# A change to a kernel

A Trainium2 kernel in raw Bass. Each change is traced through the code before it is run; then its result is given, and at the end why.

## The inputs

The reference program's inputs, by name, type and shape:

~~~text
L0_attn_x: float32 [1, 2048, 512]
L0_attn_w_qkv: float32 [512, 1536]
L0_attn_w_out: float32 [512, 512]
L0_attn_q_gain: float32 [16]
L0_ffn_gate_w: float32 [512, 8]
L0_ffn_w_gate: float32 [8, 512, 352]
L0_ffn_w_up: float32 [8, 512, 352]
L0_ffn_w_down: float32 [8, 352, 512]
L0_ffn_sw_gate: float32 [512, 704]
L0_ffn_sw_up: float32 [512, 704]
L0_ffn_sw_down: float32 [704, 512]
~~~

## The kernel

This version passes the check below. Parts that the changes do not touch are left out, as marked.

~~~python
from contextlib import ExitStack
import numpy as np
import concourse.bass as bass
import concourse.mybir as mybir
F32 = mybir.dt.float32
F32R = mybir.dt.float32r
BF16 = mybir.dt.bfloat16
I32 = mybir.dt.int32
U32 = mybir.dt.uint32
ALU = mybir.AluOpType
ACT = mybir.ActivationFunctionType
AX = mybir.AxisListType.X
P = 128
T, D = 2048, 512
NT, KC = T // P, D // P
HEADS, HD = 16, 32
HG = 4
NG = HEADS // HG
CH = 512
NC, TPC = T // CH, CH // P
E, TOPK, FH, FS = 8, 2, 352, 704
MAX_TILES = TOPK * T // P + E - 1
UNIT_EPS, LN_EPS = 1e-6, 1e-5
MASKED = -1.0e30
RSQRT_GUESS = float(0x5F3759DF)
EXP_SAFE = 80.0
STEP_AT = [0, 4, 12, 24, 40]
SLOTS = STEP_AT[-1]
PROJECT_AT = {(2, 0): 0, (2, 1): 1, (2, 2): 3, (2, 3): 4,
# ... lines 30 to 48 stand in the diff
    return min(n for n in range(STEP_AT[i], STEP_AT[i + 1]) if n not in DIRECT)
def work_at(table, slot, g):
    for (c, part), at in table.items():
        if isinstance(g, int) and g == 0 and c in (1, 2) and at < 4 and table is not NORMALISE_AT:
            at = LATE_AT.get((table is TURN_AT, c, part), at)
        ahead = c < 2 and slot >= STEP_AT[3]
        if at == slot and (not isinstance(g, int) or g + ahead < NG):
            yield g + ahead, c, part
def step_of(slot):
    i = max(n for n in range(NC) if STEP_AT[n] <= slot)
    return i, slot - STEP_AT[i]
def build(nc, x, w_qkv, w_out, q_gain, gate_w, w_gate, w_up, w_down, sw_gate, sw_up, sw_down,
          rope_cos, rope_sin, numbers, out):
    with ExitStack() as ctx:
        def sem(name):
            return ctx.enter_context(nc.semaphore(name))
        BASE = -(-nc.sbuf_base // 32) * 32
        TOP = 229344
        def at(name, offset, shape, dt):
            size = int(np.prod(shape[1:])) * (2 if dt == BF16 else 4)
            assert BASE + offset + size <= TOP, (name, offset, size)
            return nc.alloc_sbuf_tensor_at(name, shape, dt, offset=BASE + offset)
        xT_h = at("xT_h", 0, [P, KC, T], F32R)
        xT_l = at("xT_l", 32768, [P, KC, T], F32R)
        k_stack = at("k_stack", 65536, [P, HG, T], F32R)
        q_stack = at("q_stack", 98304, [P, 2, HG, CH], F32R)
        v_sb = at("v_sb", 114688, [P, NT, P], F32)
        wqkv_h = at("wqkv_h", 122880, [P, KC, 3 * P], F32R)
        wqkv_l = at("wqkv_l", 129024, [P, KC, 3 * P], F32R)
        probs = at("probs", 135168, [P, 4, HG, CH], F32)
        x_in = at("x_in", 135168, [P, 4, D], F32)
        key_sum = at("key_sum", 167936, [P, HG, CH], F32)
        qk = at("qk", 176128, [P, 2, TPC, HG, HD], F32)
# ... lines 82 to 88 stand in the diff
        sin = at("sin", 204800, [P, NC, TPC, HD // 2], F32)
        ident = at("ident", 208896, [P, P], F32)
        ident_r = at("ident_r", 206848, [P, P], F32R)
        ident_b = at("ident_b", 209408, [P, P], BF16)
        mask_b = at("mask_b", 209664, [P, P], BF16)
        ones = at("ones", 209920, [P, HD], F32)
# ... lines 95 to 97 left out
        sq_sum = at("sq_sum", 210208, [P, 2, TPC, HG], F32)
        inv_norm = at("inv_norm", 210464, [P, 2, TPC, HG], F32)
        newton = at("newton", 210592, [P, 2, TPC, HG], F32)
        shift_now = at("shift_now", 212128, [P, 2], F32)
        inv_col = at("inv_col", 210720, [P, CH // 32], F32)
        scores = ctx.enter_context(nc.psum_tensor("scores", [P, 2, 2, CH], F32))
# ... lines 104 to 109 stand in the diff
        x_loaded = [sem(f"x_loaded{n}") for n in range(4)]
        x_turned, xT_high, xT_low = sem("x_turned"), sem("xT_high"), sem("xT_low")
        w_loaded, w_high, w_low = sem("w_loaded"), sem("w_high"), sem("w_low")
        qkv_done, qkv_copied = sem("qkv_done"), sem("qkv_copied")
# ... lines 114 to 121 stand in the diff
        y_copied, y_ready = sem("y_copied"), sem("y_ready")
        y_stored = [sem(f"y_stored{n}") for n in range(2)]
        x1T_h = at("x1T_h", 0, [P, KC, T], F32R)
        x1T_l = at("x1T_l", 32768, [P, KC, T], F32R)
        x1 = at("x1", 65536, [P, NT, D], F32)
        x_res = at("x_res", 193536, [P, 4, D], F32)
        rows = at("rows", 106496, [P, 4, D], F32)
        y_raw = at("y_raw", 114688, [P, 4, NG, P], F32)
        wo_l = at("wo_l", 122880, [P, NG, D], F32R)
# ... lines 131 to 138 left out
        GATE, UP, DOWN = 0, 2 * KC * FH, 4 * KC * FH
# ... lines 140 to 145 left out
        stage = at("stage", 201728, [P, 2, D], F32)
# ... lines 147 to 155 left out
        before = at("before", R0 + 4096, [P, 2, NT, E], F32)
# ... lines 157 to 163 left out
        tiles_of = at("tiles_of", 206240, [P, E], F32)
# ... lines 165 to 232 left out
        RAW_AT = [0, KC * FH, 2 * KC * FH]
# ... lines 234 to 253 left out
        def load_y(sp, t):
            sp.dma_start(y_of(t), y_dram[:, :, t * P:(t + 1) * P].rearrange("g p t -> p g t")).then_inc(y_loaded[t % 4], 16)
            sp.dma_start(x_of(t), x_rows[t * P:(t + 1) * P, :]).then_inc(y_loaded[t % 4], 16)
        def load_piece(sp, lot, piece):
# ... lines 258 to 261 left out
            src, to = weights_of(lot)[piece], raw[:, RAW_AT[piece]:]
            if piece < 2:
                sp.dma_start(to[:, 0:KC * FH].rearrange("p (k n) -> p k n", k=KC), src.rearrange("(k p) n -> p k n", p=P)).then_inc(ffn_loaded[piece], 16)
            else:
                sp.dma_start(to[:, 0:2 * D].rearrange("p (k n) -> p k n", k=2), src[0:2 * P].rearrange("(k p) n -> p k n", p=P)).then_inc(ffn_loaded[piece], 16)
                sp.dma_start(to[0:FH - 2 * P, 2 * D:3 * D], src[2 * P:FH]).then_inc(ffn_loaded[piece], 16)
        def tail_sync(sp):
            sp.wait_ge(pv_done, SLOTS * NG)
            for n in range(2):
                sp.wait_ge(y_stored[n], 16 * NC * NG // 2)
            for t in range(TPC, NT):
# ... lines 273 to 277 left out
                if t == 2 * TPC - 1:
                    sp.wait_ge(sums_done, len(ADDING) * NG)
# ... lines 280 to 283 left out
            def store_half(t):
                sp.wait_ge(down_read, t + 1)
                sp.dma_start(half_dram[t * P:(t + 1) * P, :], stage[:, t % 2]).then_inc(half_stored[t % 2], 16)
# ... lines 287 to 314 left out
        def tail_tensor(pe):
            pe.wait_ge(wo_high, 2)
            pe.wait_ge(wo_low, 2)
            for t in range(NT):
# ... lines 319 to 322 left out
                for m, (ys, ws) in enumerate(((y_h, wo_h), (y_l, wo_h), (y_h, wo_l))):
                    for g in range(NG):
                        mm = nc.tensor.matmul(z_ps[t % 2], ys[:, t % 2, g, :], ws[:, g, :],
                                              start=(m == 0 and g == 0), stop=(m == 2 and g == NG - 1))
                mm.then_inc(projected, 1)
# ... lines 328 to 356 left out
        def pe_tile(pe, j, half, odd):
# ... lines 358 to 367 left out
            if has_last(j):
# ... lines 369 to 371 left out
                for k, (k0, kn) in enumerate(HC):
                    mm = nc.tensor.transpose(ht_ps[0:kn, k * P:(k + 1) * P], hidden[:, k0:k0 + kn], ident[:])
# ... lines 374 to 380 left out
        def pe_tile_down(pe, j):
# ... lines 382 to 386 left out
            for m, (hs, low) in enumerate(((ht_h, 0), (ht_l, 0), (ht_h, 1))):
                for k, (k0, kn) in enumerate(HC):
                    mm = nc.tensor.matmul(out_tile[:], hs[0:kn, k, :], moving(slot_before, DOWN + (low * 3 + k) * D, D, kn),
                                          start=(m == 0 and k == 0), stop=(m == 2 and k == 2))
            mm.then_inc(tile_done, 1)
        def tile_product(to, slot, first):
            for m, (xs, low) in enumerate(((xt_h, 0), (xt_l, 0), (xt_h, 1))):
                for k in range(KC):
                    mm = nc.tensor.matmul(to[:, 0:FH], xs[:, k, :], moving(slot, first + (low * KC + k) * FH, FH),
                                          start=(m == 0 and k == 0), stop=(m == 2 and k == KC - 1))
            return mm
        def turn_x_tile(pe, i, half, odd):
# ... lines 399 to 406 left out
            for k in range(KC):
                mm = nc.tensor.transpose(xt_ps[:, k * P:(k + 1) * P], x_tile[:, odd, k * P:(k + 1) * P], ident[:])
            mm.then_inc(xs_turned, 1)
        def pe_turn_x1(pe, s):
# ... lines 411 to 413 left out
            for k in range(KC):
                mm = nc.tensor.transpose(x1T_ps[s % 2][:, k * P:(k + 1) * P], x1[:, s, k * P:(k + 1) * P], ident[:])
            mm.then_inc(x1_turned, 1)
        def pe_logits(pe, s):
# ... lines 418 to 420 left out
            for m, (xs, n) in enumerate(((x1T_h, 2 * E), (x1T_l, E))):
                for k in range(KC):
                    mm = nc.tensor.matmul(logits_ps[:, first:first + n], xs[:, k, s * P:(s + 1) * P], gw_split[:, k, 0:n],
                                          start=(m == 0 and k == 0), stop=(m == 1 and k == KC - 1))
            mm.then_inc(logits_done, 1)
        def moving(slot, first, n, rows_=P):
            return ffn_w[0:rows_, bass.ds(slot, 1), first:first + n].rearrange("p a n -> p (a n)")
        def pe_shared(pe, half):
# ... lines 429 to 434 left out
            for c in range(NC + 1):
                for hc, (h0, hn) in enumerate(HC):
                    b = half * NC + c
                    if c < NC:
# ... lines 439 to 441 left out
                        for which, at_ in enumerate((GATE, UP)):
                            for m, (xs, low) in enumerate(((x1T_h, 0), (x1T_l, 0), (x1T_h, 1))):
                                for k in range(KC):
                                    mm = nc.tensor.matmul(scores[0:hn, which, n % 2, :], stationary(slot, at_, low, k, h0, hn),
# ... lines 446 to 469 left out
                    if hc == 0 and c:
# ... lines 471 to 473 left out
                        for tt in range(TPC):
# ... lines 475 to 477 left out
                            for m, (hs, low) in enumerate(((hid_h, 0), (hid_l, 0), (hid_h, 1))):
                                for k, (k0, kn) in enumerate(HC):
                                    first = DOWN + (low * 3 + k) * D
                                    mm = nc.tensor.matmul(bank[n % 2][:], hs[0:kn, k, tt * P:(tt + 1) * P], ffn_w[0:kn, slot, first:first + D],
# ... lines 482 to 519 left out
        def act_tile(act, j, half, odd):
# ... lines 521 to 525 left out
            if has_last(j):
# ... lines 527 to 530 left out
                nc.scalar.copy(ht_h[0:FH - 2 * P, 2], ht_ps[0:FH - 2 * P, 2 * P:3 * P]).then_inc(ht_high, 1)
            if has_next(j):
                act_split_x(act, j + 1, 1 - odd)
            if has_last(j):
# ... lines 535 to 540 left out
                nc.scalar.copy(y_tile[:, 1 - odd], out_tile[:]).then_inc(tile_copied, 1)
                act.wait_ge(tile_copied, j)
                act.dma_start(ys_dram[bass.ds((j - 1) * P, P), :], y_tile[:, 1 - odd]).then_inc(ys_stored[1 - odd], 16)
        def act_norm(act, c, src, done, tiles=TPC):
            act.wait_ge(ln_ready, c + 1 if done is x1_ready else NC + c + 1)
# ... lines 546 to 551 left out
        def act_shared(act, half):
            for c in range(NC):
                b = half * NC + c
                for hc, (h0, hn) in enumerate(HC):
# ... lines 556 to 567 left out
                    nc.scalar.copy(hid_h[0:hn, hc], silu[0:hn, n % 2]).then_inc(hid_high, 1)
# ... lines 569 to 578 left out
        def layernorm(n, c):
# ... lines 580 to 582 left out
            nc.vector.tensor_scalar(var_eps[:], moments[:, :, 1], LN_EPS, None, ALU.add).then_inc(ln_steps, 1)
# ... lines 584 to 596 left out
        def tail_vector(dve):
            for t in range(NT + 2):
                if t < NT:
# ... lines 600 to 604 left out
                    nc.vector.tensor_tensor(rows[:, t % 4], z_ps[t % 2], x_of(t), ALU.add).then_inc(res_added, 1)
                    dve.wait_ge(res_added, t + 1)
                    nc.vector.bn_stats(stats[:, t % TPC], rows[:, t % 4]).then_inc(ln_steps, 1)
# ... lines 608 to 625 left out
            for i in range(TPC // 2, TPC):
                t = NT - TPC + i
                nc.vector.tensor_scalar(x1[:, t], x1[:, t], moments[:, i, 0:1], rstd[:, i:i + 1],
                                        ALU.subtract, ALU.mult).then_inc(last_ready, 1)
        def dve_split_x(dve, i):
            dve.wait_ge(xt_high, i + 1)
            nc.vector.tensor_tensor(xt_l[:], xt_ps.rearrange("p (k n) -> p k n", k=KC), xt_h[:].bitcast(F32),
                                    ALU.subtract).then_inc(xt_low, 1)
        def dve_tile(dve, j, half, odd):
            if has_last(j):
# ... lines 636 to 638 left out
                nc.vector.tensor_tensor(ht_l[0:FH - 2 * P, 2], ht_ps[0:FH - 2 * P, 2 * P:3 * P],
                                        ht_h[0:FH - 2 * P, 2].bitcast(F32), ALU.subtract).then_inc(ht_low, 1)
# ... lines 641 to 652 left out
        def dve_x1T(dve, s):
            dve.wait_ge(x1T_high, s + 1)
            nc.vector.tensor_tensor(x1T_l[:, :, s * P:(s + 1) * P],
                                    x1T_ps[s % 2].rearrange("p (k n) -> p k n", k=KC),
                                    x1T_h[:, :, s * P:(s + 1) * P].bitcast(F32), ALU.subtract).then_inc(x1T_low, 1)
        def dve_shared(dve, half):
            for c in range(NC):
                b = half * NC + c
                for hc, (h0, hn) in enumerate(HC):
# ... lines 662 to 667 left out
                    nc.vector.tensor_tensor(hid_l[0:hn, hc], silu[0:hn, n % 2], hid_h[0:hn, hc].bitcast(F32), ALU.subtract).then_inc(hid_low, 1)
# ... lines 669 to 679 left out
                for tt in range(TPC):
                    n = 4 * b + tt
                    dve.wait_ge(down_done, n + 1)
                    if half == 0:
                        if n >= 2:
                            dve.wait_ge(half_stored[n % 2], 16 * (n // 2))
                        nc.vector.tensor_copy(stage[:, n % 2], bank[n % 2][:]).then_inc(down_read, 1)
                    else:
                        t = n - NT
                        nc.vector.tensor_tensor(x1[:, t], bank[n % 2][:], x1[:, t], ALU.add).then_inc(down_read, 1)
                        dve.wait_ge(down_read, n + 1)
                        nc.vector.bn_stats(stats[:, tt], x1[:, t]).then_inc(ln_steps, 1)
        def add_extras(dve, t):
            dve.wait_ge(gathered[t % 4], 32 * (t // 4 + 1))
            dve.wait_ge(half_added, t + 1)
            for k in range(TOPK):
                nc.vector.scalar_tensor_tensor(x1[:, t], extra[:, t % 4, 1 + k], weight[:, k, t:t + 1], x1[:, t],
                                               ALU.mult, ALU.add).then_inc(extras_added, 1)
# ... lines 698 to 702 left out
        step = [0]
        def done(inst):
            inst.then_inc(router_steps, 1)
            step[0] += 1
            nc.vector.wait_ge(router_steps, step[0])
        def router(dve, part):
            ve = nc.vector
# ... lines 710 to 720 left out
            elif part == 1:
# ... lines 722 to 726 left out
                for k in range(TOPK):
                    done(ve.tensor_tensor(chosen[:, k], tile_numbers[:, 0:E].unsqueeze(1).broadcast_to(wide),
                                          top_float[:, :, k:k + 1].broadcast_to(wide), ALU.is_equal))
                done(ve.tensor_tensor(chosen_b[:], chosen[:, 0], chosen[:, 1], ALU.add))
                assert step[0] == CHOSEN_STEPS
            elif part == 2:
                dve.wait_ge(counted, 1)
                done(ve.tensor_copy(total[:], counts_ps[:, NT * E:2 * NT * E].rearrange("p (t e) -> p t e", e=E)))
                src = total[:]
                for n, far in enumerate((1, 2, 4, 8)):
                    to = before[:, n % 2]
                    done(ve.tensor_copy(to[:, 0:far], src[:, 0:far]))
# ... lines 739 to 745 stand in the diff
                src = tiles_of[:]
                for n, far in enumerate((1, 2, 4)):
                    to = tile_end[:, n % 2]
                    done(ve.tensor_copy(to[:, 0:far], src[:, 0:far]))
                    done(ve.tensor_tensor(to[:, far:E], src[:, far:E], src[:, 0:E - far], ALU.add))
                    src = to
                done(ve.tensor_tensor(tile_start[:], src, tiles_of[:], ALU.subtract))
                done(ve.scalar_tensor_tensor(place[:], tile_start[:].unsqueeze(1).broadcast_to(wide), float(P), before[:, 0], ALU.mult, ALU.add))
                done(ve.tensor_tensor(place[:], place[:], counts_ps[:, 0:NT * E].rearrange("p (t e) -> p t e", e=E), ALU.add))
                for k in range(TOPK):
                    done(ve.tensor_tensor(product[:], chosen[:, k], place[:], ALU.mult))
# ... lines 757 to 778 left out
        def split_piece(pool, lot, piece):
# ... lines 780 to 782 left out
            for src, (high, low) in areas:
                one = ones[0:src.shape[0], 0:1].broadcast_to(list(src.shape))
                last = nc.gpsimd.tensor_tensor(high, src, one, ALU.mult)
            last.then_inc(ffn_high, 1)
            pool.wait_ge(ffn_high, m + 1)
            for src, (high, low) in areas:
                last = nc.gpsimd.tensor_tensor(low, src, high.bitcast(F32), ALU.subtract)
# ... lines 790 to 795 stand in the diff
            nc.gpsimd.tensor_tensor(wo_l[:], wo_raw[:], wo_h[:].bitcast(F32), ALU.subtract).then_inc(wo_low, 1)
            nc.gpsimd.tensor_tensor(gw_split[:, :, E:2 * E], gw_raw[:], gw_split[:, :, 0:E].bitcast(F32), ALU.subtract).then_inc(wo_low, 1)
        def tail_gpsimd(pool):
            for t in range(NT):
# ... lines 800 to 802 left out
                nc.gpsimd.tensor_tensor(y_l[:, t % 2], y_of(t), y_h[:, t % 2].bitcast(F32), ALU.subtract).then_inc(y_low, 1)
# ... lines 804 to 828 left out
            for t in range(NT):
# ... lines 830 to 835 left out
                nc.gpsimd.tensor_tensor(x1[:, t], x1[:, t], extra[:, t % 4, 0], ALU.add).then_inc(half_added, 1)
        x_rows = x.rearrange("b s d -> (b s) d")
        block = ctx.enter_context(nc.Block())
        def later(g):
            return not isinstance(g, int) or g > 0
# ... lines 841 to 857 left out
        def _(sp):
            for t in range(NT):
# ... lines 860 to 862 left out
                if t == 3:
                    load_w(sp, 0)
                    sp.dma_start(tile_numbers[:], numbers.rearrange("(a h) -> a h", a=1).broadcast_to([P, MAX_TILES])).then_inc(numbers_loaded, 16)
                    for to, of in ((cos, rope_cos), (sin, rope_sin)):
                        for c in range(NC):
                            sp.dma_start(to[:, c], of[c * CH:(c + 1) * CH, :].rearrange("(t p) f -> p t f", p=P)).then_inc(tables_loaded, 16)
# ... lines 869 to 890 stand in the diff
        def pe_project(g, c, tt):
            n = 4 * (NC * g + c) + tt
            if tt == 0 and c == 0:
                nc.tensor.wait_ge(w_high, g + 1)
            if later(g) or c or tt:
                nc.tensor.wait_ge(qkv_copied, n)
            tok = slice((TPC * c + tt) * P, (TPC * c + tt + 1) * P)
            for m, (xs, ws) in enumerate(((xT_h, wqkv_h), (xT_l, wqkv_h), (xT_h, wqkv_l))):
                if tt == 0 and c == 0 and m == 2:
                    nc.tensor.wait_ge(w_low, g + 1)
                for k in range(KC):
# ... lines 902 to 927 stand in the diff
                    nc.tensor.wait_ge(exp_done, 2 * n + p - 1)
                for hh in range(2):
                    h = 2 * p + hh
                    diagonal = j >= TPC * i
                    mm = nc.tensor.matmul(scores[:, p, hh, lo:CH], k_stack[0:3 * HD, h, j * P:(j + 1) * P],
                                          q_stack[0:3 * HD, i % 2, h, lo:CH], start=True, stop=not diagonal)
                    if diagonal:
                        mm = nc.tensor.matmul(scores[:, p, hh, lo:lo + P], ident_b[:], mask_b[:],
                                              start=False, stop=True)
                mm.then_inc(scores_ready, 1)
        def pe_values(g, slot):
            i, j = step_of(slot)
            n, step = SLOTS * g + slot, NC * g + i
# ... lines 941 to 943 left out
            if j == 0 and (later(g) or i):
                nc.tensor.wait_ge(y_copied, step)
            lo = max(0, (j - TPC * i) * P)
            last = TPC * (i + 1) - 1
            if slot in DIRECT:
                first = min(DIRECT & set(range(STEP_AT[i], STEP_AT[i + 1]))) == slot
                if first and (later(g) or i):
                    nc.tensor.wait_ge(sums_read, step)
# ... lines 952 to 954 left out
            for h in range(HG):
                mm = nc.tensor.matmul(y_ps[HD * h:HD * (h + 1), lo:CH],
                                      v_sb[:, j, HD * h:HD * (h + 1)], probs[:, slot % 4, h, lo:CH],
                                      start=(j == 0), stop=(j == last))
            mm.then_inc(pv_done, 1)
        def pe_sums(g, i):
            nc.tensor.wait_ge(sum_dve, added(g, STEP_AT[i + 1] - 1))
            nc.tensor.wait_ge(sum_pool, added(g, STEP_AT[i + 1] - 1))
            for h in range(HG):
                mm = nc.tensor.matmul(sums_ps[HD * h:HD * (h + 1), :], ones[:], key_sum[:, h, :], start=False, stop=False)
            mm.then_inc(sums_done, 1)
        @block.tensor
        def _(pe):
            pe.wait_ge(consts_ready, 1)
            for t in range(NT):
# ... lines 970 to 972 left out
                for k in range(KC):
                    mm = nc.tensor.transpose(scores[:, (t % 4) // 2, t % 2, k * P:(k + 1) * P],
                                             x_in[:, t % 4, k * P:(k + 1) * P], ident[:])
                mm.then_inc(x_turned, 1)
                if 0 <= t - FIRST_AFTER < TPC:
                    pe.wait_ge(xT_low, TPC)
                    pe.wait_ge(xT_high, TPC)
                    pe.wait_ge(ident_ready, 1)
# ... lines 981 to 1004 stand in the diff
        def act_copy_qkv(g, c, tt):
            C = NC * g + c
# ... lines 1007 to 1014 stand in the diff
            rows = qkv_ps[:, 0:2 * P].rearrange("p (w h d) -> p w h d", w=2, h=HG)
            nc.scalar.copy(qk[:, :, tt], rows)
            if tt == 0 and (later(g) or c):
                nc.scalar.wait_ge(q_roped, 2 * C)
                nc.scalar.wait_ge(k_roped, 2 * C)
            nc.scalar.activation(squares[:, :, tt], rows, ACT.Square)
# ... lines 1021 to 1033 stand in the diff
            if later(g) or i >= 2:
                nc.scalar.wait_ge(y_stored[i % 2], 16 * (NC // 2 * g + i // 2))
            nc.scalar.copy(y_norm[:, i % 2, :], y_ps[:]).then_inc(y_copied, 1)
        def act_exp(g, slot):
            i, j = step_of(slot)
            n = SLOTS * g + slot
            lo = max(0, (j - TPC * i) * P)
            if not later(g) and slot == 3:
                nc.scalar.wait_ge(zero_filled, 16)
            if not later(g) and slot == 0:
                nc.scalar.wait_ge(x_turned, NT)
            if later(g) or slot >= 4:
                nc.scalar.wait_ge(pv_done, n - 3)
                before = added(g if slot >= 4 else g - 1, (slot - 4) % SLOTS)
                if later(g) or before:
                    nc.scalar.wait_ge(sum_dve, before)
                    nc.scalar.wait_ge(sum_pool, before)
            for p in range(2):
                nc.scalar.wait_ge(scores_ready, 2 * n + p + 1)
                nc.scalar.activation(probs[:, slot % 4, 2 * p:2 * p + 2, lo:CH], scores[:, p, :, lo:CH], ACT.Exp,
                                     bias=shift_now[:, p:p + 1]).then_inc(exp_done, 1)
        @block.scalar
        def _(act):
            for t in range(NT):
                act.wait_ge(x_turned, t + 1)
                nc.scalar.copy(xT_h[:, :, t * P:(t + 1) * P],
# ... lines 1060 to 1068 stand in the diff
                else:
                    act.wait_ge(exp_done, 2 * SLOTS * g)
                nc.scalar.copy(shift_now[:], shift[:, bass.ds(2 * g, 2)]).then_inc(shift_copied, 1)
                act.wait_ge(shift_copied, g + 1)
                for slot in range(SLOTS):
                    act_exp(g, slot)
                    if slot in STEP_AT and (slot or later(g)):
                        i = STEP_AT.index(slot)
                        act_copy_y(g if i else g - 1, (i - 1) % NC)
# ... lines 1078 to 1084 stand in the diff
        def dve_split_w(g):
            nc.vector.wait_ge(w_loaded, 48 * (g + 1))
            if later(g):
                nc.vector.wait_ge(qkv_done, 16 * g)
            nc.vector.tensor_copy(wqkv_h[:], wqkv_raw[:]).then_inc(w_high, 1)
        def dve_rsqrt(out, work, arg, ready, steps):
            n = steps
            for do in range(2):
                if do == 0:
                    nc.vector.tensor_scalar(out.bitcast(I32), arg.bitcast(I32), 1, None, ALU.arith_shift_right).then_inc(ready, 1)
                else:
                    nc.vector.tensor_scalar(out.bitcast(I32), out.bitcast(I32), -1.0, RSQRT_GUESS, ALU.mult, ALU.add).then_inc(ready, 1)
                n += 1
                nc.vector.wait_ge(ready, n)
            for _ in range(3):
                nc.vector.scalar_tensor_tensor(work, out, -0.5, out, ALU.mult, ALU.mult).then_inc(ready, 1)
                nc.vector.wait_ge(ready, n + 1)
                nc.vector.tensor_tensor(work, work, arg, ALU.mult).then_inc(ready, 1)
                nc.vector.wait_ge(ready, n + 2)
                nc.vector.scalar_tensor_tensor(out, work, 1.5, out, ALU.add, ALU.mult).then_inc(ready, 1)
                nc.vector.wait_ge(ready, n + 3)
                n += 3
        def dve_norms(g, c):
            C = NC * g + c
            nc.vector.wait_ge(qkv_copied, 4 * (C + 1))
            nc.vector.tensor_reduce(sq_sum[:], squares[:], AX, ALU.add).then_inc(norm_steps, 1)
            nc.vector.wait_ge(norm_steps, 13 * C + 1)
            nc.vector.tensor_scalar(sq_sum[:], sq_sum[:], UNIT_EPS, None, ALU.add).then_inc(norm_steps, 1)
            nc.vector.wait_ge(norm_steps, 13 * C + 2)
            if later(g) or c:
                nc.vector.wait_ge(normed, C)
            dve_rsqrt(inv_norm[:], newton[:], sq_sum[:], norm_steps, 13 * C + 2)
            nc.vector.tensor_tensor(inv_norm[:, 0], inv_norm[:, 0],
                                    gain[:, bass.ds(HG * g, HG)].unsqueeze(1).broadcast_to([P, TPC, HG]),
                                    ALU.mult).then_inc(inv_normed, 1)
            nc.vector.wait_ge(inv_normed, C + 1)
            rows = qk[:].rearrange("p w t h d -> p (w t h) d")
            nc.vector.tensor_tensor(rows, rows, inv_norm[:].rearrange("p w t h -> p (w t h)").unsqueeze(2)
                                    .broadcast_to([P, 2 * TPC * HG, HD]), ALU.mult).then_inc(normed, 1)
            rotate(nc.vector, 0, C, c, q_products, q_roped)
        def rotate(engine, which, C, c, products, done):
            half, shape = HD // 2, [P, TPC, HG // 2, HD // 2]
            even, prod = qk[:, which, :, 0::2, :], rope_prod[:, which]
            first, second = even[:, :, :, 0:half], even[:, :, :, half:HD]
            cs, sn = [table[:, c].unsqueeze(2).broadcast_to(shape) for table in (cos, sin)]
            engine.wait_ge(normed, C + 1)
            engine.tensor_tensor(prod[:, 0], first, cs, ALU.mult)
            engine.tensor_tensor(prod[:, 1], second, sn, ALU.mult)
            engine.tensor_tensor(prod[:, 2], first, sn, ALU.mult)
            engine.tensor_tensor(prod[:, 3], second, cs, ALU.mult).then_inc(products, 1)
# ... lines 1135 to 1161 stand in the diff
            lo = max(0, (j - TPC * i) * P)
            nc.vector.wait_ge(exp_done, 2 * n + 2)
            if later(g) or added(g, slot) > 1:
                nc.vector.wait_ge(sum_dve, added(g, slot) - 1)
            if slot == first_added(i):
                if later(g) or i > ADDING[0]:
                    nc.vector.wait_ge(sums_done, sums_before(g, i))
                nc.vector.tensor_copy(key_sum[:, 0:3, :], probs[:, slot % 4, 0:3, :]).then_inc(sum_dve, 1)
            else:
                nc.vector.tensor_tensor(key_sum[:, 0:3, lo:CH], key_sum[:, 0:3, lo:CH], probs[:, slot % 4, 0:3, lo:CH],
                                        ALU.add).then_inc(sum_dve, 1)
        def dve_outputs(g, i):
            step = NC * g + i
            nc.vector.wait_ge(pv_done, SLOTS * g + STEP_AT[i + 1])
            if later(g) or i:
                nc.vector.wait_ge(y_ready, step)
            nc.vector.transpose(inv_sum[:], sums_ps[:]).then_inc(sums_read, 1)
            nc.vector.wait_ge(sums_read, step + 1)
            nc.vector.reciprocal(inv_col[:], inv_sum[:].rearrange("p (b n) -> p b n", n=32)[:, :, 0]).then_inc(sums_inverted, 1)
            nc.vector.wait_ge(sums_inverted, 2 * step + 1)
            nc.vector.transpose(inv_sum[:], inv_col[:].unsqueeze(2).broadcast_to([P, CH // 32, 32])).then_inc(sums_inverted, 1)
            nc.vector.wait_ge(sums_inverted, 2 * step + 2)
            nc.vector.wait_ge(y_copied, step + 1)
            nc.vector.tensor_tensor(y_norm[:, i % 2, :], y_norm[:, i % 2, :], inv_sum[:], ALU.mult).then_inc(y_ready, 1)
        @block.vector
        def _(dve):
            dve.wait_ge(consts_ready, 1)
            nc.vector.tensor_copy(ident_r[:], ident[:]).then_inc(ident_ready, 1)
            for t in range(NT):
                dve.wait_ge(xT_high, t + 1)
                nc.vector.tensor_tensor(xT_l[:, :, t * P:(t + 1) * P],
                                        scores[:, (t % 4) // 2, t % 2, :].rearrange("p (k n) -> p k n", k=KC),
                                        xT_h[:, :, t * P:(t + 1) * P].bitcast(F32), ALU.subtract).then_inc(xT_low, 1)
                if t == 3:
                    dve_split_w(0)
                if t == NORM_AFTER:
# ... lines 1198 to 1201 left out
                    dve.wait_ge(shift_steps, 2)
                    pairs = gain_abs[:].rearrange("p (a b) -> p a b", b=2)
                    nc.vector.tensor_tensor(shift[:], pairs[:, :, 0], pairs[:, :, 1], ALU.max).then_inc(shift_steps, 1)
                    dve.wait_ge(shift_steps, 3)
                    nc.vector.tensor_scalar(shift[:], shift[:], EXP_SAFE, 0.0, ALU.subtract, ALU.max).then_inc(shift_steps, 1)
# ... lines 1207 to 1222 stand in the diff
                    if slot not in DIRECT:
                        dve_add_keys(g, slot)
# ... lines 1225 to 1232 stand in the diff
            dve_outputs(NG - 1, NC - 1)
            tail_vector(dve)
        def pool_split_w(g):
            nc.gpsimd.wait_ge(w_high, g + 1)
            nc.gpsimd.tensor_tensor(wqkv_l[:], wqkv_raw[:], wqkv_h[:].bitcast(F32), ALU.subtract).then_inc(w_low, 1)
        def pool_rotate(g, c):
            rotate(nc.gpsimd, 1, NC * g + c, c, k_products, k_roped)
        def pool_add_keys(g, slot):
            i, j = step_of(slot)
            n = SLOTS * g + slot
# ... lines 1243 to 1249 left out
            if slot == first_added(i):
                nc.gpsimd.tensor_tensor(key_sum[:, 3, :], new, ones[:, 0:1].broadcast_to([P, CH]), ALU.mult).then_inc(sum_pool, 1)
            else:
                nc.gpsimd.tensor_tensor(key_sum[:, 3, lo:CH], key_sum[:, 3, lo:CH], new, ALU.add).then_inc(sum_pool, 1)
# ... lines 1254 to 1305 left out
~~~

## The check

Each version is built for the chip and then run in the instruction-level simulator with its race detector on. The run must end, and the outputs must be finite and agree with the reference within bounds. A version can fail by a data race, a semaphore race, a deadlock, NaN or inf, wrong values, a read of memory that it has not written, or a refusal by the build. The simulator fills memory that was never written with NaN and refuses most reads of bytes that still belong to an earlier tile.

## Change 1, to the kernel above

~~~diff
--- before.py
+++ after.py
@@ -30,19 +30,20 @@
               (3, 0): 7, (3, 1): 9, (3, 2): 10, (3, 3): 11,
               (0, 0): 25, (0, 1): 26, (0, 2): 27, (0, 3): 28,
               (1, 0): 32, (1, 1): 32, (1, 2): 34, (1, 3): 35}
-NORMALISE_AT = {(2, 0): 4, (2, 1): 5, (2, 2): 7,
-                (3, 0): 11, (3, 1): 13, (3, 2): 15,
-                (0, 0): 29, (0, 1): 30, (0, 2): 30,
-                (1, 0): 36, (1, 1): 37, (1, 2): 39}
-TURN_AT = {(2, 0): 8, (2, 1): 9, (2, 2): 10, (2, 3): 11,
-           (3, 0): 17, (3, 1): 18, (3, 2): 19, (3, 3): 20,
-           (0, 0): 32, (0, 1): 33, (0, 2): 34, (0, 3): 35,
-           (1, 0): 0, (1, 1): 1, (1, 2): 2, (1, 3): 3}
+NORMALISE_AT = {(2, 0): 4, (2, 1): 5,
+                (3, 0): 11, (3, 1): 13,
+                (0, 0): 29, (0, 1): 30,
+                (1, 0): 36, (1, 1): 37}
+TURN_AT = {(2, 0): 7, (2, 1): 8,
+           (3, 0): 15, (3, 1): 16,
+           (0, 0): 31, (0, 1): 32,
+           (1, 0): 0, (1, 1): 1}
+LOAD_W_AT = 18
 SPLIT_W_AT = 22
 SPLIT_WO_AT = 26
 DIRECT = set(range(STEP_AT[1])) | {4, 5, 6, 10, 11, 14, 15, 23, 28, 29, 30, 36, 38, 39}
 ADDING = [i for i in range(NC) if any(n not in DIRECT for n in range(STEP_AT[i], STEP_AT[i + 1]))]
-NORM_AFTER, SPLIT_AFTER = 7, 11
+NORM_AFTER = 7
 FIRST_AFTER = 5
 LATE_AT = {(False, 2, 1): 0}
 def first_added(i):
@@ -82,7 +83,8 @@
         squares = at("squares", 180224, [P, 2, TPC, HG, HD], F32)
         rope_prod = at("rope_prod", 180224, [P, 2, 4, TPC, HG // 2, HD // 2], F32)
         wqkv_raw = at("wqkv_raw", 176128, [P, KC, 3 * P], F32)
-        split = at("split", 184320, [P, 2, TPC, HG, 3, HD], F32R)
+        turned_h = at("turned_h", 184320, [P, 2, CH], F32R)
+        turned_l = at("turned_l", 188416, [P, 2, CH], F32R)
         y_norm = at("y_norm", 196608, [P, 2, CH], F32)
         inv_sum = at("inv_sum", 200704, [P, CH], F32)
         cos = at("cos", 202752, [P, NC, TPC, HD // 2], F32)
@@ -104,6 +106,7 @@
         bank = [ctx.enter_context(nc.psum_tensor(f"bank{n}", [P, CH], F32)) for n in range(4)]
         y_ps, sums_ps, qkv_ps, turn_ps = bank
         y_dram = nc.dram_tensor("y_scratch", [NG, P, T], F32, kind="Internal").ap()
+        turn_dram = nc.dram_tensor("turn_scratch", [NC, 2, 2, P, CH], F32, kind="Internal").ap()
         consts_ready, ident_ready, mask_filled = sem("consts_ready"), sem("ident_ready"), sem("mask_filled")
         tables_loaded = sem("tables_loaded")
         shift_steps, shift_copied = sem("shift_steps"), sem("shift_copied")
@@ -114,8 +117,9 @@
         norm_steps, inv_normed, sums_inverted = sem("norm_steps"), sem("inv_normed"), sem("sums_inverted")
         normed = sem("normed")
         q_products, k_products, q_roped, k_roped = sem("q_products"), sem("k_products"), sem("q_roped"), sem("k_roped")
-        split_high, split_low = sem("split_high"), sem("split_low")
-        turned, q_ready, k_ready = sem("turned"), sem("q_ready"), sem("k_ready")
+        turned, turn_high, turn_low = sem("turned"), sem("turn_high"), sem("turn_low")
+        turn_stored = [sem(f"turn_stored{n}") for n in range(2)]
+        q_stacked, k_stacked = sem("q_stacked"), sem("k_stacked")
         scores_ready, exp_done, pv_done = sem("scores_ready"), sem("exp_done"), sem("pv_done")
         sum_dve, sum_pool = sem("sum_dve"), sem("sum_pool")
         sums_done, sums_read = sem("sums_done"), sem("sums_read")
@@ -739,7 +743,7 @@
                     done(ve.tensor_tensor(to[:, far:NT], src[:, far:NT], src[:, 0:NT - far], ALU.add))
                     src = to
                 done(ve.tensor_tensor(before[:, 0], before[:, 1], total[:], ALU.subtract))
-                done(ve.tensor_scalar(tiles_of[:], before[:, 1, NT - 1], P - 1.0, None, ALU.add))
+                done(ve.tensor_scalar(tiles_of[:], before[:, 1, NT - 1], 1.0, P - 1.0, ALU.max, ALU.add))
                 done(ve.tensor_copy(tiles_int[:], tiles_of[:]))
                 done(ve.tensor_scalar(tiles_int[:], tiles_int[:], 7, None, ALU.arith_shift_right))
                 done(ve.tensor_copy(tiles_of[:], tiles_int[:]))
@@ -790,6 +794,8 @@
             last.then_inc(ffn_low, 1)
         def pool_split_wo(pool):
             pool.wait_ge(wo_loaded, 32)
+            for which in range(2):
+                pool.wait_ge(turn_stored[which], 32 * NC * NG)
             nc.gpsimd.tensor_tensor(wo_h[:], wo_raw[:], ones[:, 0:1].unsqueeze(2).broadcast_to([P, NG, D]), ALU.mult).then_inc(wo_high, 1)
             nc.gpsimd.tensor_tensor(gw_split[:, :, 0:E], gw_raw[:], ones[:, 0:1].unsqueeze(2).broadcast_to([P, KC, E]), ALU.mult).then_inc(wo_high, 1)
             pool.wait_ge(wo_high, 2)
@@ -869,22 +875,49 @@
                     sp.dma_start(gain[:], q_gain.rearrange("(a h) -> a h", a=1).broadcast_to([P, HEADS])).then_inc(tables_loaded, 16)
             sp.wait_ge(zero_made, 1)
             sp.dma_start(xs_dram.rearrange("(j p) d -> p j d", p=P), zeros[:].unsqueeze(1).broadcast_to([P, MAX_TILES, D])).then_inc(zero_filled, 16)
+            def stack(g, c, which):
+                C = NC * g + c
+                n = 2 * C + which
+                stacked, to = ((q_stacked, q_stack[:, c % 2]), (k_stacked, k_stack[:, :, c * CH:(c + 1) * CH]))[which]
+                parts = ((0, 0, 1), (0, 1, 0))[which]
+                sp.wait_ge(turn_high, n + 1)
+                sp.dma_start(turn_dram[c, which, 0], turned_h[:, which].bitcast(F32)).then_inc(turn_stored[which], 16)
+                sp.wait_ge(turn_low, n + 1)
+                sp.dma_start(turn_dram[c, which, 1], turned_l[:, which].bitcast(F32)).then_inc(turn_stored[which], 16)
+                if C:
+                    sp.wait_ge(stacked, 48 * C)
+                if which and g:
+                    sp.wait_ge(scores_ready, 2 * (SLOTS * (g - 1) + STEP_AT[3] + TPC * (c + 1)))
+                if not which and (g or c >= 2):
+                    there = g if c >= 2 else g - 1
+                    sp.wait_ge(scores_ready, 2 * (SLOTS * there + STEP_AT[(c - 2) % 4 + 1]))
+                sp.wait_ge(turn_stored[which], 32 * (C + 1))
+                for s, part in enumerate(parts):
+                    sp.dma_start(to[s * HD:(s + 1) * HD].bitcast(F32),
+                                 turn_dram[c, which, part].rearrange("(h d) n -> d h n", d=HD)).then_inc(stacked, 16)
+            def store_y(g, i):
+                step = NC * g + i
+                sp.wait_ge(y_ready, step + 1)
+                sp.dma_start(y_dram[g, :, i * CH:(i + 1) * CH], y_norm[:, i % 2, :]).then_inc(y_stored[i % 2], 16)
             def group(g):
-                for i in range(NC):
-                    if i == 2:
-                        sp.wait_ge(split_high, 4 * g + 4)
-                        sp.wait_ge(split_low, 2 * (4 * g + 4))
+                for slot in range(SLOTS):
+                    for gg, c, which in work_at(TURN_AT, slot, g):
+                        stack(gg, c, which)
+                    if slot in STEP_AT and slot:
+                        store_y(g, STEP_AT.index(slot) - 1)
+                    if slot == LOAD_W_AT:
+                        sp.wait_ge(turned, 2 * (4 * g + 4))
                         if has_following(g):
                             load_w(sp, g + 1)
                         else:
                             sp.dma_start(wo_raw[:], w_out.rearrange("(g p) n -> p g n", p=P)).then_inc(wo_loaded, 16)
                             sp.dma_start(gw_raw[:], gate_w.rearrange("(k p) n -> p k n", p=P)).then_inc(wo_loaded, 16)
-                            sp.wait_ge(y_stored[0], 16 * (NC * g + i) // 2)
+                            sp.wait_ge(y_stored[0], 16 * (NC * g + 2) // 2)
                             for t in range(TPC):
                                 load_y(sp, t)
-                    step = NC * g + i
-                    sp.wait_ge(y_ready, step + 1)
-                    sp.dma_start(y_dram[g, :, i * CH:(i + 1) * CH], y_norm[:, i % 2, :]).then_inc(y_stored[i % 2], 16)
+                store_y(g, NC - 1)
+            for which in range(2):
+                stack(0, 0, which)
             for g in range(NG):
                 group(g)
             tail_sync(sp)
@@ -902,26 +935,25 @@
                     mm = nc.tensor.matmul(qkv_ps[:, 0:3 * P], xs[:, k, tok], ws[:, k, :],
                                           start=(m == 0 and k == 0), stop=(m == 2 and k == KC - 1))
             mm.then_inc(qkv_done, 1)
-        def pe_turn(g, c, h, which):
+        def pe_turn(g, c, which):
             C = NC * g + c
-            if h == 0 and which:
-                nc.tensor.wait_ge(split_high, C + 1)
-                nc.tensor.wait_ge(split_low, 2 * (C + 1))
-            if not which:
-                nc.tensor.wait_ge(k_ready, 4 * C + h + 1)
-            elif later(g) or c or h:
-                nc.tensor.wait_ge(q_ready, 4 * C + h)
+            if which == 0:
+                nc.tensor.wait_ge(q_roped, 2 * (C + 1))
+            else:
+                nc.tensor.wait_ge(k_roped, 2 * (C + 1))
+            if later(g) or c or which:
+                nc.tensor.wait_ge(turn_low, 2 * C + which)
             for tt in range(TPC):
-                mm = nc.tensor.matmul(turn_ps[0:3 * HD, tt * P:(tt + 1) * P],
-                                      split[:, which, tt, h, :, :].rearrange("p s d -> p (s d)"), ident_r[:],
-                                      start=True, stop=True)
+                mm = nc.tensor.transpose(turn_ps[:, tt * P:(tt + 1) * P],
+                                         qk[:, which, tt].rearrange("p h d -> p (h d)"), ident[:])
             mm.then_inc(turned, 1)
         def pe_scores(g, slot):
             i, j = step_of(slot)
             n = SLOTS * g + slot
             if j == 0:
-                nc.tensor.wait_ge(q_ready, 4 * (NC * g + i + 1))
-                nc.tensor.wait_ge(k_ready, 4 * (NC * g + i + 1))
+                nc.tensor.wait_ge(q_stacked, 48 * (NC * g + i + 1))
+            if j == TPC * i:
+                nc.tensor.wait_ge(k_stacked, 48 * (NC * g + i + 1))
             lo = max(0, (j - TPC * i) * P)
             for p in range(2):
                 if later(g) or slot:
@@ -981,24 +1013,19 @@
                     pe_project(0, 0, t - FIRST_AFTER)
             pe.wait_ge(xT_low, NT)
             pe.wait_ge(xT_high, NT)
-            for h in range(HG):
-                pe_turn(0, 0, h, 1)
-                pe_turn(0, 0, h, 0)
-                pe_project(0, 1, h)
+            for which in range(2):
+                pe_turn(0, 0, which)
+            for tt in range(TPC):
+                pe_project(0, 1, tt)
             def group(g):
                 for slot in range(SLOTS):
                     pe_scores(g, slot)
                     for work in work_at(PROJECT_AT, slot, g):
                         pe_project(*work)
-                    turns = list(work_at(TURN_AT, slot, g))
-                    for n, work in enumerate(turns):
-                        pe_turn(*work, 1)
-                        if n + 1 < len(turns):
-                            pe_turn(*work, 0)
+                    for work in work_at(TURN_AT, slot, g):
+                        pe_turn(*work)
                     if slot or later(g):
                         pe_values(g if slot else g - 1, (slot - 1) % SLOTS)
-                    for work in turns[-1:]:
-                        pe_turn(*work, 0)
             each_group(pe, group)
             pe_values(NG - 1, SLOTS - 1)
             tail_tensor(pe)
@@ -1007,8 +1034,7 @@
             n = 4 * C + tt
             nc.scalar.wait_ge(qkv_done, n + 1)
             if tt == 0 and (later(g) or c):
-                nc.scalar.wait_ge(split_high, C)
-                nc.scalar.wait_ge(split_low, 2 * C)
+                nc.scalar.wait_ge(turned, 2 * C)
             if tt == 0 and c == 0:
                 nc.scalar.wait_ge(w_high, g + 1)
                 nc.scalar.wait_ge(w_low, g + 1)
@@ -1021,13 +1047,12 @@
             if later(g):
                 nc.scalar.wait_ge(pv_done, SLOTS * (g - 1) + STEP_AT[3] + 4 * c + tt + 1)
             nc.scalar.copy(v_sb[:, TPC * c + tt, :], qkv_ps[:, 2 * P:3 * P]).then_inc(qkv_copied, 1)
-        def act_copy_q(g, c, h):
+        def act_turn_high(g, c, which):
             C = NC * g + c
-            nc.scalar.wait_ge(turned, 8 * C + 2 * h + 2)
-            if h == 0 and (later(g) or c >= 2):
-                there = g if c >= 2 else g - 1
-                nc.scalar.wait_ge(scores_ready, 2 * (SLOTS * there + STEP_AT[(c - 2) % 4 + 1]))
-            nc.scalar.copy(q_stack[0:3 * HD, c % 2, h, :], turn_ps[0:3 * HD, :]).then_inc(q_ready, 1)
+            nc.scalar.wait_ge(turned, 2 * C + which + 1)
+            if later(g) or c:
+                nc.scalar.wait_ge(turn_stored[which], 32 * C)
+            nc.scalar.copy(turned_h[:, which], turn_ps[:]).then_inc(turn_high, 1)
         def act_copy_y(g, i):
             step = NC * g + i
             nc.scalar.wait_ge(pv_done, SLOTS * g + STEP_AT[i + 1])
@@ -1060,9 +1085,10 @@
                                scores[:, (t % 4) // 2, t % 2, :].rearrange("p (k n) -> p k n", k=KC)).then_inc(xT_high, 1)
                 if 0 <= t - FIRST_AFTER < TPC:
                     act_copy_qkv(0, 0, t - FIRST_AFTER)
-            for h in range(HG):
-                act_copy_q(0, 0, h)
-                act_copy_qkv(0, 1, h)
+            for which in range(2):
+                act_turn_high(0, 0, which)
+            for tt in range(TPC):
+                act_copy_qkv(0, 1, tt)
             def group(g):
                 if not later(g):
                     nc.scalar.wait_ge(shift_steps, 5)
@@ -1078,7 +1104,7 @@
                     for work in work_at(PROJECT_AT, slot, g):
                         act_copy_qkv(*work)
                     for work in work_at(TURN_AT, slot, g):
-                        act_copy_q(*work)
+                        act_turn_high(*work)
             each_group(act, group)
             act_copy_y(NG - 1, NC - 1)
             tail_scalar(act)
@@ -1135,27 +1161,11 @@
             engine.wait_ge(products, C + 1)
             engine.tensor_tensor(first, prod[:, 0], prod[:, 1], ALU.subtract).then_inc(done, 1)
             engine.tensor_tensor(second, prod[:, 2], prod[:, 3], ALU.add).then_inc(done, 1)
-        def dve_split(g, c):
-            C = NC * g + c
-            nc.vector.wait_ge(q_roped, 2 * (C + 1))
-            nc.vector.wait_ge(k_roped, 2 * (C + 1))
-            if later(g) or c:
-                nc.vector.wait_ge(turned, 8 * C)
-            rows = [qk[:, w].rearrange("p t h d -> p (t h) d") for w in range(2)]
-            parts = [split[:, w].rearrange("p t h s d -> p (t h) s d") for w in range(2)]
-            twice = [r.unsqueeze(2).broadcast_to([P, TPC * HG, 2, HD]) for r in rows]
-            nc.vector.tensor_copy(parts[0][:, :, 0:2, :], twice[0])
-            nc.vector.tensor_copy(parts[1][:, :, 0::2, :], twice[1]).then_inc(split_high, 1)
-            nc.vector.wait_ge(split_high, C + 1)
-            for w, low in ((0, 2), (1, 1)):
-                nc.vector.tensor_tensor(parts[w][:, :, low, :], rows[w], parts[w][:, :, 0, :].bitcast(F32),
-                                        ALU.subtract).then_inc(split_low, 1)
-        def dve_copy_k(g, c, h):
-            C = NC * g + c
-            nc.vector.wait_ge(turned, 8 * C + 2 * h + 1)
-            if later(g) and h == 0:
-                nc.vector.wait_ge(scores_ready, 2 * (SLOTS * (g - 1) + STEP_AT[3] + TPC * (c + 1)))
-            nc.vector.tensor_copy(k_stack[0:3 * HD, h, c * CH:(c + 1) * CH], turn_ps[0:3 * HD, :]).then_inc(k_ready, 1)
+        def dve_turn_low(g, c, which):
+            n = 2 * (NC * g + c) + which
+            nc.vector.wait_ge(turn_high, n + 1)
+            nc.vector.tensor_tensor(turned_l[:, which], turn_ps[:], turned_h[:, which].bitcast(F32),
+                                    ALU.subtract).then_inc(turn_low, 1)
         def dve_add_keys(g, slot):
             i, j = step_of(slot)
             n = SLOTS * g + slot
@@ -1207,16 +1217,13 @@
                     dve.wait_ge(shift_steps, 4)
                     nc.vector.tensor_scalar(shift[:], shift[:], -1.0, None, ALU.mult).then_inc(shift_steps, 1)
                     dve_norms(0, 0)
-                if t == SPLIT_AFTER:
-                    dve_split(0, 0)
-            for h in range(HG):
-                dve_copy_k(0, 0, h)
+            for which in range(2):
+                dve_turn_low(0, 0, which)
             dve_norms(0, 1)
-            dve_split(0, 1)
             def group(g):
                 for slot in range(SLOTS):
                     for work in work_at(TURN_AT, slot, g):
-                        dve_copy_k(*work)
+                        dve_turn_low(*work)
                     if slot in STEP_AT and (slot or later(g)):
                         i = STEP_AT.index(slot)
                         dve_outputs(g if i else g - 1, (i - 1) % NC)
@@ -1225,8 +1232,6 @@
                     for gg, c, stage in work_at(NORMALISE_AT, slot, g):
                         if stage == 0:
                             dve_norms(gg, c)
-                        if stage == 2:
-                            dve_split(gg, c)
                     if slot == SPLIT_W_AT and has_following(g):
                         dve_split_w(g + 1)
             each_group(dve, group)
~~~

### Trace

1. The diff, hunk by hunk.
 - Schedule tables: NORMALISE_AT loses stage 2; TURN_AT becomes two parts per chunk, with `(1, 0): 0, (1, 1): 1`; LOAD_W_AT = 18 is added; SPLIT_AFTER is dropped.
 - SBUF: `split` gives way to `turned_h` and `turned_l`.
 - DRAM: `turn_dram` [NC, 2, 2, P, CH] is new.
 - Semaphores: `split_high/low`, `q_ready`, `k_ready` go; `turn_high/low`, `turn_stored[2]`, `q_stacked`, `k_stacked` come.
 - Router: `tiles_of` uses max(count, 1) + 127.
 - `pool_split_wo`: waits on `turn_stored`.
 - SP queue: `stack`, `store_y`, a slot loop in `group`, and a prologue of two stacks.
 - PE: `pe_turn` becomes four fp32 transposes into `turn_ps`; `pe_scores` has new waits; prologue and slot order change.
 - ACT: `act_copy_qkv` waits on `turned`; `act_turn_high` replaces `act_copy_q`.
 - DVE: `dve_turn_low` replaces the split and the k copy.

2. Bytes. `turned_h` is 2*512*4 = 4096 bytes, 184320 to 188416; `turned_l` runs to 192512. The old `split` held 12288 bytes, to 196608, so the new pair lies inside it. `squares` and `rope_prod` end at 184320 and `y_norm` begins at 196608. No neighbour is reached.

3. Layout of the new route. `qk[:, which, tt]` flattened is [128 tokens, 128 (h d)]; its transpose puts row h*32+d, column token, in `turn_ps`. One bank holds 512 fp32, filled by tt = 0..3. The DRAM view `"(h d) n -> d h n"` with d = 32 is [32, 4, 512], and `to[s * HD:(s + 1) * HD]` is [32, 4, 512] for both stacks. Parts (0,0,1) for q and (0,1,0) for k match the removed split: q high in 0:2 and low in 2; k high in 0::2 and low in 1. The values agree. DMA from SBUF to DRAM and back is a legal route, and both sides are viewed as F32, so no cast is asked of the SP queue. Whether the builder objects to DMA-written bytes later read as F32R is not shown; the Trainium skill does not say.

4. Do the SP counts hold? `turn_stored[which]` gains 32 per chunk C, and the loads wait for `32 * (C + 1)`, so both stores have landed before the loads read the DRAM rows. The skill's DMA page requires such a completion wait, since one queue gives no order. `stacked` gains 48 per C, and a later C issues loads only after `sp.wait_ge(stacked, 48 * C)`. Reuse of `turn_dram[c]` at C+4 comes after the wait in stack C+3 for 48*(C+3), which covers C's loads. These close.

5. Overwrites of `turned_h`: ACT waits `turn_stored[which] >= 32 * C`; DVE's `turned_l` write follows `turn_high`, raised after that wait. `turn_ps`: PE waits `turn_low >= 2 * C + which` before the next transposes, and DVE's subtraction follows ACT's copy. Closed.

6. `load_w` into `wqkv_raw`, which overlaps `qk`: SP waits `turned >= 2 * (4 * g + 4)`, that is, all eight turns of the group, the last at slot 16, before LOAD_W_AT 18. PE reached those after `q_roped` and `k_roped`. Closed.

7. Router: with k empty experts the tile count is at most 32 + (7 - k) + k = 39 = MAX_TILES. Closed.

8. Prologue. PE: `pe_turn(0, 0, 0)` and `pe_turn(0, 0, 1)` bring `turned` to 2. The second waits `turn_low >= 1`, given by DVE `dve_turn_low(0, 0, 0)` after ACT `act_turn_high(0, 0, 0)`. Then `pe_project(0, 1, 0..3)`. ACT copies (0,1,0): C = 1, wait `turned >= 2`, met. After (0,1,3), `qkv_copied` is 8 and `turned` is 2. Nothing else in the prologue turns c = 1.

9. Slot 0 of group 0. Does the ACT wait on `turned` still suit the slot order? Formerly `act_copy_qkv` for c = 2 waited `split_high >= 2` and `split_low >= 4`, supplied by `dve_split(0, 1)` before the group began. The new wait is `nc.scalar.wait_ge(turned, 2 * C)` with C = 2, hence 4. It needs both `pe_turn(0, 1, 0)` and `pe_turn(0, 1, 1)`, which TURN_AT places at slots 0 and 1.

10. PE in slot 0: `pe_scores(0, 0)` waits `q_stacked` and `k_stacked` 48, supplied by the SP prologue. Then PROJECT_AT: (2,0) is at 0, and `LATE_AT = {(False, 2, 1): 0}` moves (2,1) from 1 to 0 when g is the integer 0. `pe_project(0, 2, 0)` has n = 8 and waits `qkv_copied >= 8`: met; `qkv_done` becomes 9. `pe_project(0, 2, 1)` has n = 9 and waits `qkv_copied >= 9`. The TURN_AT loop comes after the PROJECT_AT loop, so `turned` is still 2.

11. ACT in slot 0: `act_exp(0, 0)` completes, then `act_copy_qkv(0, 2, 0)` meets `qkv_done >= 9` and stops at `turned >= 4`. The increment `qkv_copied` to 9 is the last line of that function. PE waits for ACT's 9 while ACT waits for a `turned` of 4 that only PE can raise, with both turns behind PE's blocked wait.

12. Could omitted lines free it? `each_group` is not printed, so g might be a register from the start. Then LATE_AT does not apply: slot 0 does (2,0) and turn (1,0), bringing `turned` to 3. PE in slot 1 passes `pe_scores`, since `exp_done` is 2 after ACT's slot 0, then `pe_project(g, 2, 1)` waits `qkv_copied` 9 before `pe_turn(g, 1, 1)`. ACT still holds at 4. The circle remains. The `turned` increments are only in `pe_turn`, whose printed calls are the prologue and the slot loop, so nothing else supplies them.

13. Other chunks for comparison. c = 3 projects at 7 with (2,1) turned at 8: ACT slot 7 waits `turned` 6, PE turns (2,0) at 7 and (2,1) at 8; the next project is (3,1) at 9, so PE reaches slot 8's turn. That one clears, which shows the c = 2 placement to be the odd one.

14. Forecast: the cycle at c = 2 is met in the first slots of group 0 on every schedule, since PE and ACT each run their waits in program order. The DRAM round trip itself is ordered. The remaining doubt is an unseen build rule on F32R bytes. The run should stop with PE waiting on `qkv_copied` and ACT on `turned`.

Verdict before the run: it deadlocks (chance of passing: 3 in 100).

### Result

The version deadlocked.

~~~text
DeadlockException: Deadlock detected!
simulate(): machine quiescent with 42 timeline(s) still parked — deadlock:
  core 0 I-1032: parked on SemWait { wait: SyncWait { sync_type: semaphore, id: 117, ant_name: Some("qkv_copied"), wait_mode: sem_ge_imm, wait_value: Some(9), wait_reg: None }, receive_overhead_ns: 29 }
  core 0 I-11791: parked on SemWait { wait: SyncWait { sync_type: semaphore, id: 121, ant_name: Some("normed"), wait_mode: sem_ge_imm, wait_value: Some(3), wait_reg: None }, receive_overhead_ns: 35 }
~~~

## Trying a fix

Steps 9 to 11 found it: the parked `qkv_copied` wait for 9 is `pe_project(0, 2, 1)`; `normed` 3 is downstream. Both turns of a chunk must precede the next chunk's first copy. The same slip sits at slots 7 and 32, so the projections move later.

~~~diff
--- before.py
+++ after.py
@@ -27,8 +27,8 @@
 STEP_AT = [0, 4, 12, 24, 40]
 SLOTS = STEP_AT[-1]
-PROJECT_AT = {(2, 0): 0, (2, 1): 1, (2, 2): 3, (2, 3): 4,
-              (3, 0): 7, (3, 1): 9, (3, 2): 10, (3, 3): 11,
+PROJECT_AT = {(2, 0): 2, (2, 1): 2, (2, 2): 3, (2, 3): 4,
+               (3, 0): 9, (3, 1): 9, (3, 2): 10, (3, 3): 11,
               (0, 0): 25, (0, 1): 26, (0, 2): 27, (0, 3): 28,
-              (1, 0): 32, (1, 1): 32, (1, 2): 34, (1, 3): 35}
+               (1, 0): 33, (1, 1): 33, (1, 2): 34, (1, 3): 35}
 NORMALISE_AT = {(2, 0): 4, (2, 1): 5,
                 (3, 0): 11, (3, 1): 13,
@@ -46,5 +46,5 @@
 NORM_AFTER = 7
 FIRST_AFTER = 5
-LATE_AT = {(False, 2, 1): 0}
+LATE_AT = {}
 def first_added(i):
     return min(n for n in range(STEP_AT[i], STEP_AT[i + 1]) if n not in DIRECT)
~~~

Turns at 0/1, 7/8 and 31/32 now precede first projections at 2, 9 and 33, so `act_turn_high` runs before the copy that waits on `turned`. Each chunk still finishes projecting by slots 4, 11 and 35, in time for its norms. No bytes or counts change. The risk is a fault in left-out lines that the deadlock hid, such as the Pool schedule or the tail's reuse of SBUF; it weighs moderately. Chance of passing: 75 in 100.

The patched version passed the check.

The run confirms that the three shifted chunk starts, with `LATE_AT` emptied, free the schedule, and that the check finds no further fault in the left-out Pool and tail lines; on a chip it was not run. It cures the fault, with every wait kept. It moves the projection work of slots 0, 1, 7 and 32 to slots 2, 9 and 33. Both turns could instead be issued ahead of those projections on PE and ACT (not run). No run tested the slot 7 and 32 hunks alone.

## Why change 1 failed

The rule comes from the code: each engine meets its waits in program order, so a circle of waits in queue order never clears. The single `qk` may be overwritten only after both turns have read it, and the second turn needs `act_turn_high` of the first, which ACT must reach before that overwrite. On PE both turns must also stand before any `pe_project` that waits for the `qkv_copied` of that overwrite.

The earlier kernel waited on `split_high` and `split_low`, which `dve_split(0, 1)` supplied before the group. A chip would hang too (not run); the Trainium skill's page on debugging hangs names unsatisfiable semaphore waits as a cause.

The trace in hindsight. The forecast was right, and steps 9 to 11 decided it. The message prints two of the 42 parked timelines: PE's wait on `qkv_copied` is one, and ACT's wait on `turned` is not printed but follows from the code.

Step 13 is false: "That one clears". `pe_turn(0, 2, 1)` waits `turn_low` >= 5, which needs `act_turn_high(0, 2, 0)`; in slot 7 ACT places that after `act_copy_qkv(0, 3, 0)`, which waits `turned` >= 6 while PE has raised 5. Nor is c = 2 "the odd one": at slot 32 PE issues projects (1, 0) and (1, 1) before turn (0, 1), so chunk C = 5 waits for 10 and holds at 9. Neither later circle was reached by a run: the first deadlock came before them, and the patched version moves the projections at both places.

Step 12 rested on the left-out `each_group`. The build's acceptance settles step 3's doubt about a refusal over F32R bytes, and the patched version's pass shows that the DRAM round trip gives right values in the check.

To carry over. When a wait before a buffer's reuse is moved to a later stage's semaphore, run each queue's slot order by hand, and check that every increment the wait needs can be issued without work the waiting engine itself does afterwards.
